# A change to a kernel

A Trainium2 kernel in raw Bass. Each change is traced through the code before it is run; then its result is given, and at the end why.

## The inputs

From the reference program:

~~~python
kernel_name = 'mk_sandwich_d1_jaxref_r4_3f0395'
_drawn_inputs = setup_inputs
def setup_inputs(seed: int=0):
    np.random.seed(seed)
    _w = jnp.asarray
    def _L0_attn_setup():
        import jax, jax.numpy as jnp
        import numpy as np
        D_MODEL = 256
        N_HEADS = 16
        D_HEAD = D_MODEL // N_HEADS
        SCALE = 1.0 / np.sqrt(D_HEAD).astype(np.float32)
        def _feature_map(x):
            return jax.nn.elu(x) + 1.0
        key = jax.random.key(seed)
        ks = jax.random.split(key, 7)
        b, s = (4, 512)
        w = 1.0 / np.sqrt(D_MODEL).astype(np.float32)
        return {'x': jax.random.normal(ks[0], (b, s, D_MODEL), dtype=jnp.float32), 'Wq': jax.random.normal(ks[1], (D_MODEL, D_MODEL), dtype=jnp.float32) * w, 'Wk': jax.random.normal(ks[2], (D_MODEL, D_MODEL), dtype=jnp.float32) * w, 'Wv': jax.random.normal(ks[3], (D_MODEL, D_MODEL), dtype=jnp.float32) * w, 'Wo': jax.random.normal(ks[4], (D_MODEL, D_MODEL), dtype=jnp.float32) * w, 'Wg': jax.random.normal(ks[5], (N_HEADS, D_MODEL), dtype=jnp.float32) * w, 'bg': jax.random.normal(ks[6], (N_HEADS,), dtype=jnp.float32) * 0.02}
    _L0_attn_in = _L0_attn_setup()
    def _L0_ffn_setup():
        import jax, jax.numpy as jnp
        import numpy as np
        EXPERTS = 8
        TOP_K = 2
        def swiglu(x, w1, w2, w3):
            h = x @ w1
            return h * jax.nn.sigmoid(h) * (x @ w2) @ w3
        key = jax.random.key(seed)
        ks = jax.random.split(key, 9)
        B, S, D = (4, 512, 256)
        H = 2 * D
        s = 0.02
        x = jax.random.normal(ks[0], (B, S, D), dtype=jnp.float32)
        gate_w = jax.random.normal(ks[1], (D, EXPERTS), dtype=jnp.float32) * s
        ew1 = jax.random.normal(ks[2], (EXPERTS, D, H), dtype=jnp.float32) * s
        ew2 = jax.random.normal(ks[3], (EXPERTS, D, H), dtype=jnp.float32) * s
        ew3 = jax.random.normal(ks[4], (EXPERTS, H, D), dtype=jnp.float32) * s
        sw1 = jax.random.normal(ks[5], (D, H), dtype=jnp.float32) * s
        sw2 = jax.random.normal(ks[6], (D, H), dtype=jnp.float32) * s
        sw3 = jax.random.normal(ks[7], (H, D), dtype=jnp.float32) * s
        return {'x': x, 'gate_w': gate_w, 'ew1': ew1, 'ew2': ew2, 'ew3': ew3, 'sw1': sw1, 'sw2': sw2, 'sw3': sw3}
    _L0_ffn_in = _L0_ffn_setup()
    _d = {'L0_attn_x': _L0_attn_in['x'], 'L0_attn_Wq': _L0_attn_in['Wq'], 'L0_attn_Wk': _L0_attn_in['Wk'], 'L0_attn_Wv': _L0_attn_in['Wv'], 'L0_attn_Wo': _L0_attn_in['Wo'], 'L0_attn_Wg': _L0_attn_in['Wg'], 'L0_attn_bg': _L0_attn_in['bg'], 'L0_ffn_gate_w': _L0_ffn_in['gate_w'], 'L0_ffn_ew1': _L0_ffn_in['ew1'], 'L0_ffn_ew2': _L0_ffn_in['ew2'], 'L0_ffn_ew3': _L0_ffn_in['ew3'], 'L0_ffn_sw1': _L0_ffn_in['sw1'], 'L0_ffn_sw2': _L0_ffn_in['sw2'], 'L0_ffn_sw3': _L0_ffn_in['sw3']}
    _x0 = _d['L0_attn_x']
    _d['L0_attn_x'] = jax.random.normal(jax.random.fold_in(jax.random.key(seed), 1), (2, 2048, 256), dtype=_x0.dtype)
    del _x0
    return _d
def setup_inputs(seed=0):
    import zlib
    import numpy as np
    out = dict(_drawn_inputs(seed))
    spreads = {}
    factors = {'L0_attn_bg': 2.829}
    for name, (base, spread) in spreads.items():
        noise = np.random.default_rng([zlib.crc32(name.encode()), seed]).standard_normal(out[name].shape)
        drawn = base * np.exp(spread * noise) if base else spread * noise
        out[name] = jnp.asarray(drawn.astype(out[name].dtype))
    for name, factor in factors.items():
        out[name] = (out[name] * factor).astype(out[name].dtype)
    return out
~~~

## The kernel

This version passes the check below. Parts that the changes do not touch are left out, as marked.

~~~python
from contextlib import ExitStack
import concourse.bass as bass
from concourse import mybir
ALU = mybir.AluOpType
ACT = mybir.ActivationFunctionType
F32 = mybir.dt.float32
F16 = mybir.dt.float16
BF16 = mybir.dt.bfloat16
U32 = mybir.dt.uint32
I32 = mybir.dt.int32
AX_X = mybir.AxisListType.X
RMAX = bass.bass_isa.ReduceOp.max
EPS = 1e-5
class Step:
    def __init__(self, half, side, kind=None):
        self.half, self.side, self.kind = half, side, kind
# ... lines 17 to 23 left out
    def index(self):
        return self.half * 2 + self.side
    @property
    def fixed(self):
        return isinstance(self.half, int)
def due(eng, sem, per, step, k):
# ... lines 30 to 32 left out
    eng.wait_ge(sem, n)
def due_dma(eng, sems, step, n=1):
    if step.fixed and step.half < 0:
        return
    eng.wait_ge(sems[step.side], (step.half + 1) * (16 * n))
def sandwich_kernel(nc, x, Wq, Wk, Wv, Wo, Wg, bg, gate_w, ew1, ew2, ew3, sw1, sw2, sw3, out):
    P = 128
    B, SEQ, D = x.shape
# ... lines 41 to 43 left out
    KC = D // P
    GH = P // DH
    GR = HEADS // GH
    SETH = 4
    NS = B * HEADS // SETH
    C = SEQ // P
    TOK = B * SEQ
    E = gate_w.shape[1]
    TOPK = 2
    H = ew1.shape[2]
    HC = H // P
    NE = E + 1
    HEAD = 6
    MW = KC * H
    CAP = TOK + P
# ... lines 59 to 61 left out
    RT = TOPK * TOK // P + E
# ... lines 63 to 69 left out
    with ctx:
        def sem(name):
            return ctx.enter_context(nc.semaphore(name))
        def sb(name, shape, dt=F32):
            return ctx.enter_context(nc.sbuf_tensor(name, shape, dt))
        xs_d = nc.dram_tensor("xs_scratch", [ROWS, D], F32).ap()
        ys_d = nc.dram_tensor("ys_scratch", [RT * P, D], F32).ap()
        x1_d = nc.dram_tensor("x1_scratch", [TOK, D], F32).ap()
        bank = [ctx.enter_context(nc.psum_tensor(f"bank{n}", [P, 512], F32)) for n in range(8)]
        W = sb("W", [P, NE, 3, MW])
        W16 = W[:].rearrange("p e m n -> p (e m n)").bitcast(F16).rearrange(
            "p (e m s n) -> p e m s n", e=NE, m=3, s=2)
        ident = sb("ident", [P, P])
        half_neg = sb("half_neg", [P, 2])
        wts_all = sb("wts_all", [P, C, B, TOPK])
        pos_all = sb("pos_all", [P, C, B * TOPK], U32)
        wmax = sb("wmax", [P, 2, NE])
        w_scale = sb("w_scale", [P, 3, NE])
        tab = sb("tab", [1, 2, RT], I32)
        choice_all = sb("choice_all", [P, C, B * TOPK])
        place_all = sb("place_all", [P, C, B * TOPK])
        iota8 = sb("iota8", [P, E])
        capoff = sb("capoff", [P, E])
        rowid = sb("rowid", [P, 1])
        total = sb("total", [P, E])
        pad_row = sb("pad_row", [P, E], U32)
        zrow = sb("zrow", [P, D])
# ... lines 97 to 102 stand in the diff
        dve_chain = sem("dve_chain")
        phase_a = ExitStack()
        def sa(name, shape, dt=F32):
            return phase_a.enter_context(nc.sbuf_tensor(name, shape, dt))
        late = W[:, HEAD:NE].rearrange("p e m n -> p (e m n)")
        taken = [0]
        def in_late(*shape):
# ... lines 110 to 113 left out
            assert taken[0] <= (NE - HEAD) * 3 * MW
# ... lines 115 to 121 left out
        wT = sa("wT", [P, 5, KC, D])
        gw = sa("gw", [P, KC, E])
# ... lines 124 to 132 left out
        x_in = [sa(f"x_in{n}", [P, B, D]) for n in range(2)]
        x_res = [sa(f"x_res{n}", [P, B, D]) for n in range(2)]
        st1 = sa("st1", [P, B, 6])
        mv1 = [sa(f"mv1_{n}", [P, B, 2]) for n in range(2)]
# ... lines 137 to 145 stand in the diff
        gT = sa("gT", [P, GR, B, P])
        ghi = sa("ghi", [P, GR, B, P], BF16)
        gt1 = sa("gt1", [P, GR, B, P])
        gr1 = sa("gr1", [P, GR, B, P])
        gparts = [sa(f"gparts{n}", [P, GR, B, P], BF16) for n in range(2)]
# ... lines 151 to 159 stand in the diff
        um = sa("um", [P, B, GR, P])
        state = sa("state", [P, B, GR, P])
        yT = [sa(f"yT{n}", [P, B, GR, P]) for n in range(2)]
        sto = sa("sto", [P, B, 6])
# ... lines 164 to 171 left out
        xn2T = sa("xn2T", [P, KC, B * P])
        lg = sa("lg", [P, B, E])
# ... lines 174 to 179 left out
        oh = sa("oh", [P, B, TOPK, E])
        chosen = sa("chosen", [P, B, E])
        csum = sa("csum", [P, E])
        slot = sa("slot", [P, B, E])
        posf = sa("posf", [P, B * TOPK])
        posi = [sa(f"posi{n}", [P, B * TOPK], U32) for n in range(2)]
        pA, pG, pY, pU, X0, X1 = bank[0:2], bank[2:4], bank[4], bank[5], bank[6], bank[7]
        names = ("wraw_loaded wT_done wT_ready xn_stats rstd1_ready xn_ready xT_done xnT_ready q_done rq_ready"
                 " eq_ready qT_ready k_done rk_ready ek_ready kT_ready g_done eg_ready g1_ready gT_ready ghi_ready"
                 " gpool gparts_ready gam_ready qg_ready qbd_ready v_done v_ready ktok_done gbc_done decay_ready"
# ... lines 190 to 192 left out
        S = {n: sem(n) for n in names}
        CONSTANTS = 24
        x_loaded = [sem(f"x_loaded{n}") for n in range(2)]
        xr_loaded = [sem(f"xr_loaded{n}") for n in range(2)]
        x1_stored = [sem(f"x1_stored{n}") for n in range(2)]
        xs_stored = [sem(f"xs_stored{n}") for n in range(2)]
        scattered = [sem(f"scattered{n}") for n in range(2)]
        s_total = sem("s_total")
        s_totals = sem("s_totals")
        s_pad = sem("s_pad_rows")
        s_padded = sem("s_padded")
        s_wmax = sem("s_wmax")
# ... lines 205 to 210 stand in the diff
        def settle(eng):
            eng.nop(nofuse=True)
        def free2(ap):
            return ap.rearrange("p a b -> p (a b)")
        def free3(ap):
            return ap.rearrange("p a b c -> p (a b c)")
        FIRST, LAST = -1, C
        LOOP = (3, C - 1)
        def run_bodies(eng, body):
            for i in range(FIRST, LOOP[0]):
                body(Step.of(i))
            with eng.Fori(LOOP[0] // 2, LOOP[1] // 2) as j:
                body(Step(j, 1))
                body(Step(j + 1, 0))
            for i in range(LOOP[1], LAST + 1):
                body(Step.of(i))
        def has(step):
            return not step.fixed or 0 <= step.index < C
        def sync_a(sp):
# ... lines 230 to 238 left out
            def body(i):
                a1, a3 = i + 1, i + -1
                if has(a1):
                    due(sp, S["xn_ready"], B, a1 + -2, B)
                    sp.dma_start(x_in[a1.side][:, :, :], x_by_step[a1.index]).then_inc(x_loaded[a1.side], 16)
                if has(a3):
                    due(sp, S["x1_ready"], 1, a3 + -2, 1)
                    sp.dma_start(x_res[a3.side][:, :, :], x_by_step[a3.index]).then_inc(xr_loaded[a3.side], 16)
                    due(sp, S["x1_ready"], 1, a3, 1)
                    sp.dma_start(x1_by_step[a3.index], x1[a3.side][:, :, :]).then_inc(x1_stored[a3.side], 16)
                    due(sp, S["xn2_ready"], B, a3, B)
                    sp.dma_start(xs_by_step[a3.index], xn2[a3.side][:, :, :]).then_inc(xs_stored[a3.side], 16)
            run_bodies(sp, body)
        def load_experts(act, first, end):
            for e in range(first, end):
                src = (ew1[e - 1], ew2[e - 1], ew3[e - 1]) if e else (sw1, sw2, sw3)
                for m in range(3):
                    act.dma_start(W[:, e, m, :].rearrange("p (c n) -> p c n", c=KC if m < 2 else HC),
                                  src[m].rearrange("(c p) n -> p c n", p=P)).then_inc(s_w[int(e >= HEAD)], 16)
        def scalar_a(act):
# ... lines 259 to 272 left out
            def body(i):
                a1, a2, a3 = i + 1, i, i + -1
                if has(a1):
                    due(act, S["xT_done"], 1, a1, 1)
                    due(act, S["v_done"], 1, a1 + -2, 1)
                    act.activation(free2(xnT[a1.side][:, :, :]), X1[:, :], ACT.Copy).then_inc(S["xnT_ready"], 1)
# ... lines 279 to 285 left out
                if has(a3):
                    due(act, S["xn2T_done"], 1, a3, 1)
                    due(act, S["gate_done"], 1, a3 + -1, 1)
                    act.activation(free2(xn2T[:, :, :]), X1[:, :], ACT.Copy).then_inc(S["xn2T_ready"], 1)
                if has(a1):
                    due(act, S["v_done"], 1, a1, 1)
                    due(act, S["U_done"], 1, a1 + -2, 1)
                    for b in range(B):
                        act.activation(vp[a1.side][:, b, :, DH:2 * DH],
                                       X0[:, b * D:(b + 1) * D].rearrange("p (h j) -> p h j", j=DH), ACT.Copy)\
# ... lines 296 to 298 left out
                    act.activation(free3(ghi[:, :, :, :]), free3(gT[:, :, :, :]), ACT.Copy)\
                       .then_inc(S["ghi_ready"], 1)
                if has(a3):
                    due(act, S["top_ready"], 1, a3, 1)
                    due(act, S["wts_ready"], 1, a3 + -1, 1)
                    act.activation(ew[:, :], dv[:, :], ACT.Exp).then_inc(S["ew_ready"], 1)
                if has(a2):
# ... lines 306 to 311 stand in the diff
            load_experts(act, HEAD, NE)
        def pool_a(pool):
            made = [0]
            def link(ins):
                made[0] += 1
                ins.then_inc(s_init, 1)
                pool.wait_ge(s_init, made[0])
# ... lines 319 to 329 left out
            link(pool.affine_select(out=sel[:, :, :], in_=sel[:, :, :], compare_op=ALU.is_ge, fill=0.0,
                                    base=0, pattern=[[-DH, GH], [0, P]], channel_multiplier=1))
            link(pool.affine_select(out=sel[:, :, :], in_=sel[:, :, :], compare_op=ALU.is_ge, fill=0.0,
# ... lines 333 to 349 left out
            def rstd(dst, mv, col, per, i, stats, ready, used):
                due(pool, S[stats], B, i, B)
                settle(pool)
                pool.tensor_scalar(ve[:, col, :], mv[:, :, 1], EPS, None, ALU.add).then_inc(S["pool_chain"], 1)
# ... lines 354 to 364 left out
            def body(i):
# ... lines 366 to 375 left out
                if has(a3):
                    due(pool, S["o_stats"], B, a3, B)
                    settle(pool)
                    pool.tensor_scalar(ve[:, 1, :], mvo[:, :, 1], EPS, None, ALU.add).then_inc(S["rstdo_ready"], 1)
# ... lines 380 to 387 left out
                    pool.tensor_tensor(free2(x1[a3.side][:, :, :]), free2(ln_o[:, :, :]),
                                       free2(x_res[a3.side][:, :, :]), ALU.add).then_inc(S["x1_ready"], 1)
                    due(pool, S["x1_stats"], B, a3, B)
                    settle(pool)
                    pool.tensor_scalar(ve[:, 2, :], mv2[:, :, 1], EPS, None, ALU.add).then_inc(S["rstd2_ready"], 1)
# ... lines 393 to 396 left out
                if has(a1):
# ... lines 398 to 400 left out
                    pool.tensor_scalar(free3(gt1[:, :, :, :]), free3(ghi[:, :, :, :]), part_mask[:, 0:1], None,
                                       ALU.mult).then_inc(S["gpool"], 1)
                    due(pool, S["gpool"], 4, a1, 1)
                    pool.tensor_tensor(free3(gr1[:, :, :, :]), free3(gT[:, :, :, :]), free3(gt1[:, :, :, :]),
                                       ALU.subtract).then_inc(S["gpool"], 1)
# ... lines 406 to 413 left out
                    pool.tensor_scalar(gt1[:, :, :, 1:P].rearrange("p g b t -> p (g b) t"),
                                       gp[:, :, :, 1:P].rearrange("p g b t -> p (g b) t"), part_mask[:, 1:2], None,
                                       ALU.mult).then_inc(S["gpool"], 1)
                    due(pool, S["gpool"], 4, a1, 4)
                    pool.tensor_tensor(gp[:, :, :, 1:P].rearrange("p g b t -> p (g b) t"),
                                       gr1[:, :, :, 1:P].rearrange("p g b t -> p (g b) t"),
                                       gt1[:, :, :, 1:P].rearrange("p g b t -> p (g b) t"), ALU.subtract)\
# ... lines 421 to 423 left out
                    pool.tensor_tensor(free3(qg[a1.side][:, :, :, :]), free3(qT[a1.side][:, :, :, :]),
                                       free3(gam[a1.side][:, :, :, :]), ALU.mult).then_inc(S["qg_ready"], 1)
                    block_diagonal(a1, 1)
                if has(a3):
                    due(pool, S["pos_ready"], 1, a3, 1)
                    due(pool, S["xn2_ready"], B, a3, B)
                    for b in range(B):
                        for k in range(TOPK):
                            settle(pool)
                            pool.indirect_dma_start(
# ... lines 434 to 440 stand in the diff
            pool.wait_ge(s_pad, 1)
            for e in range(E):
                settle(pool)
                pool.indirect_dma_start(xs_d[:, :], bass.IndirectOffsetOnAxis(ap=pad_row[:, e:e + 1], axis=0),
                                        zrow[:, :], None).then_inc(s_padded, 16)
        def tensor_a(pe):
# ... lines 447 to 449 left out
            for n in range(5):
                for k in range(KC):
# ... lines 452 to 457 left out
            def project(i, n, dst, done):
                for g in range(GR):
                    for k in range(KC):
                        last = mm(dst[:, g * B * P:(g + 1) * B * P], wT[:, n, k, g * P:(g + 1) * P],
                                  xnT[i.side][:, k, :], start=(k == 0), stop=(k == KC - 1))
# ... lines 463 to 499 left out
            def body(i):
# ... lines 501 to 563 left out
                if A1:
# ... lines 565 to 569 left out
                    last.then_inc(S["v_done"], 1)
# ... lines 571 to 605 left out
            pe.wait_ge(S["csum_ready"], 2 * C)
            pe.wait_ge(S["pos_ready"], C)
            mm(X1[:, 0:E], ones[:, :], csum[:, :], start=True, stop=True).then_inc(s_total, 1)
        def largest(first, end):
            late_ = int(first > 0)
            nc.vector.wait_ge(s_w[late_], 16 * 3 * (end - first))
            nc.vector.tensor_reduce(wmax[:, 0, first:end], W[:, first:end].rearrange("p e m n -> p e (m n)"), AX_X,
                                    ALU.max, apply_absolute_value=True).then_inc(s_wmax, 1)
        def scales(link, dve, first, end):
            V = nc.vector
            dve.wait_ge(s_wall, 1 + int(first > 0))
            at = slice(first, end)
            link(V.tensor_scalar(wmax[:, 0, at], wmax[:, 1, at], 1e-30, None, ALU.max))
            link(V.tensor_scalar(wmax[:, 1, at].bitcast(I32), wmax[:, 0, at].bitcast(I32), 0x7F800000, None,
                                 ALU.bitwise_and))
            link(V.tensor_scalar(w_scale[:, 0, at], wmax[:, 1, at], 4.0, None, ALU.mult))
            link(V.reciprocal(w_scale[:, 1, at], w_scale[:, 0, at]))
            link(V.tensor_tensor(w_scale[:, 2, at], w_scale[:, 0, at], w_scale[:, 0, at], ALU.mult))
            V.tensor_tensor(w_scale[:, 2, at], w_scale[:, 2, at], w_scale[:, 0, at], ALU.mult).then_inc(s_scale, 1)
        def vector_a(dve):
# ... lines 626 to 633 left out
            V.tensor_reduce(part_mask[:, :], tmp8[:, :, :], AX_X, ALU.add).then_inc(s_vinit, 1)
            dve.wait_ge(S["wraw_loaded"], 16 * (5 + 2 * GR))
            V.tensor_scalar(nbg[:, :], nbg[:, :], -1.0, None, ALU.mult).then_inc(s_vinit, 1)
# ... lines 637 to 639 left out
            chains = {n: sem(f"dve_{n}_chain") for n in ("s1", "so", "s2", "S", "top", "wt", "pos")}
# ... lines 641 to 651 left out
            def scan(i, s):
                due(dve, S["gbc_done"], NS, i, s + 1)
                due(dve, S["kd_ready"], NS, i, s - 1)
                V.tensor_tensor_scan(free2(decay[s % 2][:, :, :]), pG[s % 2][:, :], free2(diag4[:, :, :]), 0.0,
                                     ALU.mult, ALU.add).then_inc(S["decay_ready"], 1)
            def weigh(i, s):
# ... lines 658 to 661 left out
                V.tensor_tensor(free2(probs[s % 2][:, :, :]), pA[s % 2][:, :], free2(decay[s % 2][:, :, :]), ALU.mult)\
# ... lines 663 to 666 left out
                hs = slice(q * SETH * DH, (q + 1) * SETH * DH)
                V.tensor_tensor(kd[:, b, g, hs].rearrange("p (h d) -> p h d", d=DH),
                                pU[:, (b * GR + g) * P:(b * GR + g + 1) * P][:, hs].rearrange("p (h d) -> p h d", d=DH),
                                decay[s % 2][:, :, P - 1:P].broadcast_to([P, SETH, DH]), ALU.mult)\
                 .then_inc(S["kd_ready"], 1)
            def feature(i, src, ready, e_ready, dst, e):
                due(dve, S[e_ready], 1, i, 1)
                V.scalar_tensor_tensor(free3(dst[i.side][:, :, :, :]), src[:, :], 1.0, e[:, :], ALU.add, ALU.max)\
                 .then_inc(S[ready], 1)
# ... lines 676 to 681 stand in the diff
                    due(dve, S["ln_ready"], B, a3 + -1, B)
                    stat(a3, "so", [X0[:, b * D:(b + 1) * D] for b in range(B)], sto, mvo, "o_stats")
                if A1:
                    due_dma(dve, x_loaded, a1)
# ... lines 686 to 747 left out
                if A1:
                    due(dve, S["qg_ready"], 1, a1 + -2, 1)
                    for g in range(GR):
                        for b in range(B):
                            V.tensor_tensor_scan(gam[a1.side][:, g, b, :], gT[:, g, b, :], zeros[:, :], 1.0,
                                                 ALU.mult, ALU.add).then_inc(S["gam_ready"], 1)
                if A3:
                    due(dve, S["gate_done"], 1, a3, 1)
                    t = chains["top"]
                    V.tensor_copy(free2(lg[:, :, :]), X1[:, 0:B * E]).then_inc(t, 1)
# ... lines 758 to 766 left out
                    V.tensor_tensor(dv[:, :], mx[:, :, 1], mx[:, :, 0], ALU.subtract).then_inc(S["top_ready"], 1)
# ... lines 768 to 784 left out
                if A3:
                    c = chains["wt"]
                    due(dve, S["ew_ready"], 1, a3, 1)
                    V.tensor_scalar(wtmp[:, 0, :], ew[:, :], 1.0, None, ALU.add).then_inc(c, 1)
# ... lines 789 to 791 left out
                    V.tensor_copy(wts_all[:, bass.ds(a3.index, 1), :, 0], wtmp[:, 1, :].unsqueeze(1)).then_inc(c, 1)
                    V.tensor_tensor(wts_all[:, bass.ds(a3.index, 1), :, 1], wtmp[:, 1, :].unsqueeze(1),
                                    ew[:, :].unsqueeze(1), ALU.mult).then_inc(S["wts_ready"], 1)
                if A2:
                    weigh(a2, 7)
                if A3:
# ... lines 798 to 801 left out
                    V.tensor_tensor(slot[:, :, :], X1[:, B * E:2 * B * E].rearrange("p (b e) -> p b e", e=E),
                                    capoff[:, :].unsqueeze(1).broadcast_to([P, B, E]), ALU.add).then_inc(c, 1)
                    V.tensor_tensor(csum[:, :], csum[:, :], chosen[:, 0, :], ALU.add).then_inc(S["csum_ready"], 1)
                    due(dve, S["csum_ready"], 2, a3, 1)
                    V.tensor_tensor(csum[:, :], csum[:, :], chosen[:, 1, :], ALU.add).then_inc(S["csum_ready"], 1)
                    due(dve, c, N, a3, 1)
                    for b in range(B):
                        for k in range(TOPK):
                            V.tensor_tensor_reduce(out=oh[:, b, k, :], in0=oh[:, b, k, :], in1=slot[:, b, :],
                                                   scale=1.0, scalar=0.0, op0=ALU.mult, op1=ALU.add,
                                                   accum_out=posf[:, b * TOPK + k:b * TOPK + k + 1]).then_inc(c, 1)
                    due(dve, c, N, a3, 1 + B * TOPK)
                    due_dma(dve, scattered, a3 + -2, B * TOPK)
                    V.tensor_copy(place_all[:, bass.ds(a3.index, 1), :], posf[:, :].unsqueeze(1)).then_inc(c, 1)
                    V.tensor_copy(choice_all[:, bass.ds(a3.index, 1), :].rearrange("p c (b k) -> p (c b) k", b=B),
                                  mif[:, :, 0:TOPK]).then_inc(c, 1)
                    V.tensor_copy(posi[a3.side][:, :], posf[:, :]).then_inc(S["pos_ready"], 1)
                if A2:
# ... lines 820 to 822 left out
                    V.tensor_tensor(um[:, :, :, :].rearrange("p b g (h d) -> p (b g) h d", d=DH),
                                    pU[:, :].rearrange("p (a h d) -> p a h d", a=B * GR, d=DH),
                                    hmask[:, :].unsqueeze(1).unsqueeze(3).broadcast_to([P, B * GR, GH, DH]), ALU.mult)\
                     .then_inc(S["um_ready"], 1)
                    due(dve, S["um_ready"], 1, a2, 1)
                    due(dve, S["gam_ready"], GR * B, a2, GR * B)
                    for b in range(B):
                        for g in range(GR):
# ... lines 831 to 885 stand in the diff
        xl = [sc(f"xl{n}", [P, KC, P], F16) for n in range(2)]
        sl = [sc(f"sl{n}", [P, H]) for n in range(2)]
        gg = [sc(f"gg{n}", [P, H]) for n in range(2)]
        gh = [sc(f"gh{n}", [P, HC, P], F16) for n in range(2)]
        gl = [sc(f"gl{n}", [P, HC, P], F16) for n in range(2)]
        yo = [sc(f"yo{n}", [P, D]) for n in range(2)]
        ysh = sc("ysh", [P, ST, D])
        gi = [sc(f"gi{n}", [P, B * TOPK], U32) for n in range(2)]
        ya = [[[sc(f"ya{n}_{b}{k}", [P, D]) for k in range(TOPK)] for b in range(B)] for n in range(2)]
        cmb = [sc(f"cmb{n}", [P, B, D]) for n in range(2)]
        lnc = [sc(f"lnc{n}", [P, B, D]) for n in range(2)]
        x1c = W[:, 1:NE].rearrange("p e m n -> p (e m n)")[:, 0:B * C * D].rearrange(
            "p (b c d) -> p b c d", b=B, c=C)
        stc = [sc(f"stc{n}", [P, B, 6]) for n in range(2)]
        mvc = [sc(f"mvc{n}", [P, B, 2]) for n in range(2)]
        vec = [sc(f"vec{n}", [P, B]) for n in range(2)]
# ... lines 902 to 908 stand in the diff
        yo_stored = [sem(f"yo_stored{n}") for n in range(2)]
        namesC = "gi_ready mix1 mix2 stat1 stats_ready vare vare2 rstd_ready shift_ready lnc_ready oc_ready".split()
        U = {n: sem("c_" + n) for n in namesC}
        x1_loaded = [sem(f"x1_loaded{n}") for n in range(2)]
        ya_loaded = [sem(f"ya_loaded{n}") for n in range(2)]
        out_stored = sem("out_stored")
        HOOK = (EARLY // 4, EARLY // 2 - 1)
        MIX0 = RT + C + 3
        ENDS = MIX0 + C + 4
        def run_tiles(eng, body, largest_late=None, scale_late=None):
            def turns(first, end, kind):
                with eng.Fori(first, end) as j:
                    body(Step(j, 0, kind))
                    body(Step(j, 1, kind))
            def peeled(first, end):
                for t in range(first, end):
                    body(Step.of(t))
# ... lines 926 to 950 left out
        def expert_of(eng, t):
            if not is_routed(t):
                return bass.ds(0, 1)
            if t.fixed and t.index == EARLY:
                eng.wait_ge(s_tab, 1)
            return bass.ds(entry(eng, 0, t, E), 1)
        def sync_b(sp):
            for n in range(2):
                sp.wait_ge(xs_stored[n], 16 * C // 2)
            def body(t):
                if is_tile(t + 2):
                    u = t + 2
                    if is_routed(u):
                        if u.fixed and u.index == EARLY:
                            for n in range(2):
                                sp.wait_ge(scattered[n], 16 * B * TOPK * C // 2)
                            sp.wait_ge(s_padded, 16 * E)
                            sp.wait_ge(s_tab, 1)
                        e, row = entry(sp, 0, u, E), entry(sp, 1, u, SHARED - P)
                        sp.wait_ge(T["experts_split"], e)
# ... lines 971 to 974 left out
                    sp.dma_start(xt[t.side][:, :], xs_d[bass.ds(row, P), :]).then_inc(xt_loaded[t.side], 16)
                u = t + -2
                if is_tile(u) and is_routed(u):
                    due(sp, T["yo_ready"], 1, u, 1)
                    sp.dma_start(ys_d[bass.ds((u.index - EARLY) * P, P), :], yo[u.side][:, :])\
                      .then_inc(yo_stored[u.side], 16)
                c = t + -(MIX0 + 1)
                if c.fixed and c.index == 0:
                    sp.wait_ge(T["yo_ready"], T0)
                    for n in range(2):
                        sp.wait_ge(x1_stored[n], 16 * C // 2)
                if is_step(c) or is_step(c + -2):
                    due(sp, U["oc_ready"], 1, c + -2, 1)
                if is_step(c):
                    sp.dma_start(x1c[:, :, bass.ds(c.index, 1), :].rearrange("p b c d -> p (b c) d"),
                                 x1_by_step[c.index]).then_inc(x1_loaded[c.side], 16)
                if is_step(c + -2):
                    u = c + -2
                    sp.dma_start(out.rearrange("b (c p) d -> c p b d", p=P)[u.index],
                                 x1c[:, :, bass.ds(u.index, 1), :].rearrange("p b c d -> p (b c) d"))\
                      .then_inc(out_stored, 16)
            run_tiles(sp, body)
# ... lines 997 to 1003 stand in the diff
                    last = nc.tensor.transpose(pT[:, k * P:(k + 1) * P], xt[t.side][:, k * P:(k + 1) * P], ident[:, :])
                last.then_inc(T["xtT_done"], 1)
            def turn_g(t):
                due(pe, T["gg_ready"], 1, t, 1)
# ... lines 1008 to 1010 left out
            def hidden(t, e, m, dst, done, between=None):
                n = 0
                for k in range(KC):
                    if k == 1 and between is not None:
                        between()
                    for a, s in ((xh, 0), (xh, 1), (xl, 0)):
                        last = mm(dst[t.side][:, :], a[t.side][:, k, :],
                                  W16[:, e, m, s, k * H:(k + 1) * H], start=(n == 0), stop=(n == 3 * KC - 1))
# ... lines 1019 to 1035 left out
            def body(t):
                if t.fixed and t.index > NT + 1:
# ... lines 1038 to 1042 left out
                if is_tile(t):
                    due(pe, T["xl_ready"], 1, t, 1)
                    hidden(t, e, 0, pH1, "h1_done", between=lambda: transposes(t))
                else:
                    transposes(t)
                if is_tile(t):
                    hidden(t, e, 1, pH2, "h2_done")
                if is_tile(t + -2):
# ... lines 1051 to 1059 stand in the diff
                    due(act, T["ggT_done"], 1, u, 1)
                    due(act, T["y_done"], 1, u + -2, 1)
                    act.activation(gh[u.side][:, :, :].rearrange("p c t -> p (c t)"), pGT[:, :], ACT.Copy)\
                       .then_inc(T["gh_ready"], 1)
                if is_tile(t + 1):
                    u = t + 1
                    due(act, T["xtT_done"], 1, u, 1)
                    due(act, T["h2_done"], 1, u + -2, 1)
                    act.activation(xh[u.side][:, :, :].rearrange("p k t -> p (k t)"), pT[:, 0:D], ACT.Copy)\
                       .then_inc(T["xh_ready"], 1)
                if is_tile(t):
                    e = expert_of(act, t)
                    due(act, T["h1_done"], 1, t, 1)
                    due(act, T["gg_ready"], 1, t + -2, 1)
                    act.activation(sl[t.side][:, :], pH1[t.side][:, :], ACT.Silu, scale=w_scale[:, 0, e])\
# ... lines 1075 to 1083 left out
                if is_tile(t + -2):
# ... lines 1085 to 1090 left out
                    else:
                        dst = ysh[:, bass.ds(chunk(u), 1), :].rearrange("p a d -> p (a d)")
                    act.activation(dst, pYB[u.side][:, 0:D], ACT.Copy, scale=w_scale[:, 2, e])\
                       .then_inc(T["yo_ready"], 1)
            act.wait_ge(s_scale, 1)
# ... lines 1096 to 1114 stand in the diff
                due(dve, U["lnc_ready"], B, c + -2, B)
                for b in range(B):
                    V.scalar_tensor_tensor(cmb[c.side][:, b, :], ya[c.side][b][0][:, :],
                                           wts_all[:, bass.ds(c.index, 1), b, 0],
                                           ysh[:, bass.ds(c.index + b * C, 1), :].rearrange("p c d -> p (c d)"),
                                           ALU.mult, ALU.add).then_inc(U["mix1"], 1)
                for b in range(B):
                    due(dve, U["mix1"], B, c, b + 1)
                    V.scalar_tensor_tensor(cmb[c.side][:, b, :], ya[c.side][b][1][:, :],
                                           wts_all[:, bass.ds(c.index, 1), b, 1],
                                           cmb[c.side][:, b, :], ALU.mult, ALU.add).then_inc(U["mix2"], 1)
# ... lines 1126 to 1134 left out
            def residual(c):
# ... lines 1136 to 1138 left out
                V.tensor_tensor(x_, lnc[c.side][:, :, :], x_, ALU.add).then_inc(U["oc_ready"], 1)
            def body(t):
                if is_tile(t + -1):
# ... lines 1142 to 1144 left out
                    V.tensor_tensor(gl[u.side][:, :, :].rearrange("p c t -> p (c t)"), pGT[:, :],
                                    gh[u.side][:, :, :].rearrange("p c t -> p (c t)"), ALU.subtract)\
                     .then_inc(T["gl_ready"], 1)
                if is_tile(t + 1):
                    u = t + 1
                    due(dve, T["xh_ready"], 1, u, 1)
                    due(dve, T["h2_done"], 1, u + -2, 1)
                    V.tensor_tensor(xl[u.side][:, :, :].rearrange("p k t -> p (k t)"), pT[:, 0:D],
                                    xh[u.side][:, :, :].rearrange("p k t -> p (k t)"), ALU.subtract)\
                     .then_inc(T["xl_ready"], 1)
# ... lines 1155 to 1157 left out
                if is_tile(t):
                    e = expert_of(dve, t)
                    due(dve, T["silu_ready"], 1, t, 1)
                    due(dve, T["h2_done"], 1, t, 1)
                    due(dve, T["ggT_done"], 1, t + -2, 1)
                    V.scalar_tensor_tensor(gg[t.side][:, :], sl[t.side][:, :], w_scale[:, 1, e], pH2[t.side][:, :],
# ... lines 1164 to 1169 stand in the diff
            def split(e):
                whole = W[:, e].rearrange("p m n -> p (m n)")
                if e > 1:
                    pool.wait_ge(T["experts_split"], e - 1)
                pool.tensor_tensor(wtmp_p[:, :, :].rearrange("p m n -> p (m n)"), whole,
                                   w_scale[:, 1, e:e + 1].broadcast_to([P, 3 * MW]), ALU.mult).then_inc(T["pool_split"], 1)
                pool.wait_ge(T["pool_split"], 2 * e - 1)
                settle(pool)
                pool.tensor_copy(W16[:, e, :, 0, :], wtmp_p[:, :, :]).then_inc(T["pool_split"], 1)
                pool.wait_ge(T["pool_split"], 2 * e)
                pool.tensor_tensor(W16[:, e, :, 1, :], wtmp_p[:, :, :], W16[:, e, :, 0, :], ALU.subtract)\
                    .then_inc(T["experts_split"], 1)
            pool.wait_ge(s_scale, 1)
            split(1)
            pool.wait_ge(s_wmax, 2)
            pool.partition_all_reduce(wmax[:, 1, HEAD:NE], wmax[:, 0, HEAD:NE], P, RMAX).then_inc(s_wall, 1)
            for e in range(2, HEAD):
                split(e)
            pool.wait_ge(s_scale, 2)
            for e in range(HEAD, NE):
                split(e)
# ... lines 1191 to 1196 stand in the diff
                settle(pool)
                pool.tensor_copy(gi[c.side][:, :].unsqueeze(1), pos_all[:, bass.ds(c.index, 1), :])\
                    .then_inc(U["gi_ready"], 1)
                due(pool, U["gi_ready"], 1, c, 1)
                for b in range(B):
                    for k in range(TOPK):
                        settle(pool)
                        pool.indirect_dma_start(ya[c.side][b][k][:, :], None, ys_d[:, :], bass.IndirectOffsetOnAxis(
                            ap=gi[c.side][:, b * TOPK + k:b * TOPK + k + 1], axis=0)).then_inc(ya_loaded[c.side], 16)
            def rstd(c):
                due(pool, U["stats_ready"], B, c, B)
                settle(pool)
                pool.tensor_scalar(vec[c.side][:, :], mvc[c.side][:, :, 1], EPS, None, ALU.add).then_inc(U["vare"], 1)
# ... lines 1210 to 1214 left out
                pool.tensor_tensor(vec[c.side][:, :], mvc[c.side][:, :, 0], rsc[c.side][:, :], ALU.mult)\
# ... lines 1216 to 1220 left out
            def body(c):
# ... lines 1222 to 1276 left out
~~~

## The check

Each version is built for the chip and then run in the instruction-level simulator with its race detector on. The run must end, and the outputs must be finite and agree with the reference within bounds. A version can fail by a data race, a semaphore race, a deadlock, NaN or inf, wrong values, a read of memory that it has not written, or a refusal by the build. The simulator fills memory that was never written with NaN and refuses most reads of bytes that still belong to an earlier tile.

## Change 1, to the kernel above

~~~diff
--- before.py
+++ after.py
@@ -97,6 +97,10 @@
         tile_f = sb("tile_f", [1, RT])
         te = sb("te", [P, 5, E])
         te_i = sb("te_i", [P, E], I32)
+        tb = sb("tb", [1, 8, RT])
+        tg = sb("tg", [1, 2, RT, E])
+        found = sb("found", [P, C * B * TOPK, E])
+        wpart = sb("wpart", [P, HEAD, 3])
         s_w = [sem(f"s_w_loaded{n}") for n in range(2)]
         s_init = sem("s_init")
         s_vinit = sem("s_vinit")
@@ -137,9 +141,12 @@
         ve = sa("ve", [P, 3, B])
         rs1 = [sa(f"rs1_{n}", [P, B]) for n in range(2)]
         xn = sa("xn", [P, B, D])
-        xnT = [sa(f"xnT{n}", [P, KC, B * P]) for n in range(2)]
+        xnT_ = sa("xnT", [P, 2, KC, B * P])
+        xnT = [xnT_[:, n] for n in range(2)]
         rneg = sa("rneg", [P, GR * B * P])
-        ef = [sa(f"ef{n}", [P, GR * B * P]) for n in range(2)]
+        ef_ = sa("ef", [P, 2, GR * B * P])
+        ef = [ef_[:, n] for n in range(2)]
+        wtmp_b = [ef_[:, :, :].rearrange("p n t -> p (n t)"), xnT_[:, :, :, :].rearrange("p n k t -> p (n k t)")]
         qT = [sa(f"qT{n}", [P, GR, B, P]) for n in range(2)]
         kT = [sa(f"kT{n}", [P, GR, B, P]) for n in range(2)]
         eg = sa("eg", [P, GR, B, P])
@@ -151,9 +158,6 @@
         gam = [in_late(GR, B, P) for n in range(2)]
         qg = [in_late(GR, B, P) for n in range(2)]
         vp = [in_late(B, HEADS, VW) for n in range(2)]
-        tb = sa("tb", [1, 8, RT])
-        tg = sa("tg", [1, 2, RT, E])
-        found = sa("found", [P, C * B * TOPK, E])
         decay = [sa(f"decay{n}", [P, SETH, P]) for n in range(2)]
         probs = [sa(f"probs{n}", [P, SETH, P]) for n in range(2)]
         kd = sa("kd", [P, B, GR, P])
@@ -205,6 +209,9 @@
         s_wall = sem("s_wmax_all")
         s_scale = sem("s_scale")
         s_tab = sem("s_table")
+        s_wpart = sem("s_wmax_parts")
+        s_place = sem("s_place")
+        w_scaled, w_high, w_low = sem("w_scaled"), sem("w_high"), sem("w_low")
         x_by_step = x.rearrange("b (c p) d -> c p b d", p=P)
         x1_by_step = x1_d.rearrange("(b c p) d -> c p b d", b=B, p=P)
         xs_by_step = xs_d[SHARED:SHARED + TOK, :].rearrange("(b c p) d -> c p b d", b=B, p=P)
@@ -306,6 +313,10 @@
                     due(act, S["PV_done"], NS, a2, NS)
                     due(act, S["o_done"], 1, a2 + -2, 1)
                     act.activation(free3(yT[a2.side][:, :, :, :]), pY[:, :], ACT.Copy).then_inc(S["yT_ready"], 1)
+                if a2.fixed and a2.index == C - 1:
+                    for m in range(3):
+                        act.wait_ge(w_scaled, m + 1)
+                        act.activation(W16[:, 0, m, 0, :], wtmp_b[m % 2], ACT.Copy).then_inc(w_high, 1)
             run_bodies(act, body)
             act.wait_ge(S["U_done"], C)
             act.wait_ge(S["state_ready"], C * GR * B)
@@ -434,7 +445,7 @@
                                 xs_d[:, :], bass.IndirectOffsetOnAxis(
                                     ap=posi[a3.side][:, b * TOPK + k:b * TOPK + k + 1], axis=0),
                                 xn2[a3.side][:, b, :], None).then_inc(scattered[a3.side], 16)
-                if a3.fixed and a3.index == 1:
+                if i.fixed and i.index == C - 1:
                     pool.wait_ge(s_wmax, 1)
                     pool.partition_all_reduce(wmax[:, 1, 0:HEAD], wmax[:, 0, 0:HEAD], P, RMAX).then_inc(s_wall, 1)
             run_bodies(pool, body)
@@ -676,6 +687,8 @@
             def body(i):
                 a1, a2, a3 = i + 1, i, i + -1
                 A1, A2, A3 = has(a1), has(a2), has(a3)
+                if i.fixed and i.index == LOOP[1]:
+                    largest_of_parts()
                 if A3:
                     due(dve, S["o_done"], 1, a3, 1)
                     due(dve, S["rstdo_ready"], 2, a3 + -1, 1)
@@ -831,55 +844,53 @@
                             V.scalar_tensor_tensor(state[:, b, g, :], state[:, b, g, :],
                                                    gam[a2.side][:, g, b, P - 1:P], um[:, b, g, :],
                                                    ALU.mult, ALU.add).then_inc(S["state_ready"], 1)
-                if a3.fixed and a3.index == 1:
-                    largest(0, HEAD)
-            run_bodies(dve, body)
+                if a2.fixed and a2.index == C - 1:
+                    split_shared()
+                if not i.fixed:
+                    at = slice(0, 2) if i.side else slice(2, 3)
+                    e = bass.ds(i.half - (LOOP[0] + 1 - i.side) // 2, 1)
+                    V.tensor_reduce(wpart[:, e, at], W[:, e, at, :], AX_X, ALU.max, apply_absolute_value=True)\
+                     .then_inc(s_wpart, 1)
+                if i.fixed and i.index == LOOP[0] - 1:
+                    dve.wait_ge(s_w[0], 16 * 3 * HEAD)
             n = [0]
             def link(ins):
                 n[0] += 1
                 ins.then_inc(dve_chain, 1)
                 dve.wait_ge(dve_chain, n[0])
+            def largest_of_parts():
+                dve.wait_ge(s_wpart, 2 * HEAD)
+                V.tensor_reduce(wmax[:, 0, 0:HEAD], wpart[:, :, :], AX_X, ALU.max).then_inc(s_wmax, 1)
+            def split_shared():
+                scales(link, dve, 0, HEAD)
+                dve.wait_ge(s_scale, 1)
+                dve.wait_ge(S["v_done"], C)
+                dve.wait_ge(S["kT_ready"], C)
+                def scaled(m):
+                    if m >= 2:
+                        dve.wait_ge(w_low, m - 1)
+                    V.tensor_scalar(wtmp_b[m % 2], W[:, 0, m, :], w_scale[:, 1, 0:1], None, ALU.mult)\
+                     .then_inc(w_scaled, 1)
+                def low(m):
+                    dve.wait_ge(w_high, m + 1)
+                    V.tensor_tensor(W16[:, 0, m, 1, :], wtmp_b[m % 2], W16[:, 0, m, 0, :], ALU.subtract)\
+                     .then_inc(w_low, 1)
+                scaled(0)
+                scaled(1)
+                low(0)
+                scaled(2)
+                low(1)
+                low(2)
+            run_bodies(dve, body)
             dve.wait_ge(s_total, 1)
             link(V.tensor_copy(total[:, :], X1[:, 0:E]))
             link(V.tensor_tensor(slot[:, 0, :], total[:, :], capoff[:, :], ALU.add))
             link(V.tensor_scalar(slot[:, 1, :], slot[:, 0, :], rowid[:, :], None, ALU.add))
             V.tensor_copy(pad_row[:, :], slot[:, 1, :]).then_inc(s_pad, 1)
-            scales(link, dve, 0, HEAD)
-            link(V.tensor_scalar(te[:, 0, :], total[:, :], (P - 1) / 2.0, 1.0 / P, ALU.add, ALU.mult))
-            link(V.tensor_copy(te_i[:, :], te[:, 0, :]))
-            link(V.tensor_copy(te[:, 1, :], te_i[:, :]))
-            link(V.memset(te[:, 2, :], 0.0))
-            link(V.tensor_tensor_scan(te[:, 3, :], te[:, 1, :], te[:, 2, :], 0.0, ALU.add, ALU.add))
-            link(V.tensor_tensor(te[:, 0, :], te[:, 3, :], te[:, 1, :], ALU.subtract))
-            link(V.scalar_tensor_tensor(te[:, 4, :], te[:, 0, :], float(P), capoff[:, :], ALU.mult, ALU.subtract))
-            n_all = C * B * TOPK
-            link(V.tensor_tensor(found[:, :, :], choice_all[:, :, :].rearrange("p c n -> p (c n)").unsqueeze(2)
-                                 .broadcast_to([P, n_all, E]),
-                                 iota8[:, :].unsqueeze(1).broadcast_to([P, n_all, E]), ALU.is_equal))
-            link(V.tensor_tensor(found[:, :, :], found[:, :, :],
-                                 te[:, 4, :].unsqueeze(1).broadcast_to([P, n_all, E]), ALU.mult))
-            link(V.tensor_reduce(choice_all[:, :, :].rearrange("p c n -> p (c n)"), found[:, :, :], AX_X, ALU.add))
-            link(V.tensor_tensor(place_all[:, :, :], place_all[:, :, :], choice_all[:, :, :], ALU.add))
-            link(V.tensor_copy(pos_all[:, :, :], place_all[:, :, :]))
-            end, tiles = te[0:1, 3, :], te[0:1, 1, :]
-            link(V.tensor_tensor(tg[:, 0], tile_f[:, :].unsqueeze(2).broadcast_to([1, RT, E]),
-                                 end.unsqueeze(1).broadcast_to([1, RT, E]), ALU.is_ge))
-            link(V.tensor_reduce(tb[:, 0, :], tg[:, 0], AX_X, ALU.add))
-            link(V.tensor_tensor(tg[:, 1], tg[:, 0], tiles.unsqueeze(1).broadcast_to([1, RT, E]), ALU.mult))
-            link(V.tensor_reduce(tb[:, 1, :], tg[:, 1], AX_X, ALU.add))
-            link(V.tensor_tensor(tb[:, 2, :], tile_f[:, :], tb[:, 1, :], ALU.subtract))
-            link(V.tensor_scalar(tb[:, 3, :], tb[:, 0, :], float(CAP), None, ALU.mult))
-            link(V.scalar_tensor_tensor(tb[:, 4, :], tb[:, 2, :], float(P), tb[:, 3, :], ALU.mult, ALU.add))
-            link(V.tensor_scalar(tb[:, 5, :], tb[:, 0, :], float(E), None, ALU.is_lt))
-            link(V.tensor_tensor(tb[:, 6, :], tb[:, 4, :], tb[:, 5, :], ALU.mult))
-            link(V.tensor_scalar(tb[:, 0, :], tb[:, 0, :], float(E - 1), 1.0, ALU.min, ALU.add))
-            link(V.tensor_copy(tab[:, 0, :], tb[:, 0, :]))
-            V.tensor_copy(tab[:, 1, :], tb[:, 6, :]).then_inc(s_tab, 1)
         phase_a.close()
         phase_b = ExitStack()
         def sc(name, shape, dt=F32):
             return phase_b.enter_context(nc.sbuf_tensor(name, shape, dt))
-        wtmp_b = [sc(f"wtmp_b{n}", [P, MW]) for n in range(2)]
         wtmp_p = sc("wtmp_p", [P, 3, MW])
         xt = [sc(f"xt{n}", [P, D]) for n in range(2)]
         xh = [sc(f"xh{n}", [P, KC, P], F16) for n in range(2)]
@@ -902,7 +913,7 @@
         rsc = [sc(f"rsc{n}", [P, B]) for n in range(2)]
         shiftc = [sc(f"shiftc{n}", [P, B]) for n in range(2)]
         pT, pH1, pH2, pGT, pYB = bank[0], bank[1:3], bank[3:5], bank[5], bank[6:8]
-        namesB = ("late_chain pool_split experts_split w_scaled w_high w_low xtT_done xh_ready xl_ready h1_done h2_done"
+        namesB = ("late_chain pool_split experts_split xtT_done xh_ready xl_ready h1_done h2_done"
                   " silu_ready gg_ready ggT_done gh_ready gl_ready y_done yo_ready").split()
         T = {n: sem("b_" + n) for n in namesB}
         xt_loaded = [sem(f"xt_loaded{n}") for n in range(2)]
@@ -997,7 +1008,7 @@
             sp.wait_ge(out_stored, 16 * C)
         def tensor_b(pe):
             mm = nc.tensor.matmul
-            pe.wait_ge(T["w_low"], 3)
+            pe.wait_ge(w_low, 3)
             def turn_x(t):
                 due_dma(pe, xt_loaded, t)
                 for k in range(KC):
@@ -1051,9 +1062,6 @@
                     project(t + -2, e_before)
             run_tiles(pe, body)
         def scalar_b(act):
-            for m in range(3):
-                act.wait_ge(T["w_scaled"], m + 1)
-                act.activation(W16[:, 0, m, 0, :], wtmp_b[m % 2][:, :], ACT.Copy).then_inc(T["w_high"], 1)
             def body(t):
                 if is_tile(t + -1):
                     u = t + -1
@@ -1096,19 +1104,46 @@
             run_tiles(act, body)
         def vector_b(dve):
             V = nc.vector
-            dve.wait_ge(s_scale, 1)
-            for m in range(3):
-                V.tensor_scalar(wtmp_b[m % 2][:, :], W[:, 0, m, :], w_scale[:, 1, 0:1], None, ALU.mult)\
-                 .then_inc(T["w_scaled"], 1)
-                dve.wait_ge(T["w_high"], m + 1)
-                dve.wait_ge(T["w_scaled"], m + 1)
-                V.tensor_tensor(W16[:, 0, m, 1, :], wtmp_b[m % 2][:, :], W16[:, 0, m, 0, :], ALU.subtract)\
-                 .then_inc(T["w_low"], 1)
             n = [0]
             def link(ins):
                 n[0] += 1
                 ins.then_inc(T["late_chain"], 1)
                 dve.wait_ge(T["late_chain"], n[0])
+            def tiles_of_experts():
+                link(V.tensor_scalar(te[:, 0, :], total[:, :], (P - 1) / 2.0, 1.0 / P, ALU.add, ALU.mult))
+                link(V.tensor_copy(te_i[:, :], te[:, 0, :]))
+                link(V.tensor_copy(te[:, 1, :], te_i[:, :]))
+                link(V.memset(te[:, 2, :], 0.0))
+                link(V.tensor_tensor_scan(te[:, 3, :], te[:, 1, :], te[:, 2, :], 0.0, ALU.add, ALU.add))
+                link(V.tensor_tensor(te[:, 0, :], te[:, 3, :], te[:, 1, :], ALU.subtract))
+                link(V.scalar_tensor_tensor(te[:, 4, :], te[:, 0, :], float(P), capoff[:, :], ALU.mult, ALU.subtract))
+            def expert_of_tiles():
+                end, tiles = te[0:1, 3, :], te[0:1, 1, :]
+                link(V.tensor_tensor(tg[:, 0], tile_f[:, :].unsqueeze(2).broadcast_to([1, RT, E]),
+                                     end.unsqueeze(1).broadcast_to([1, RT, E]), ALU.is_ge))
+                link(V.tensor_reduce(tb[:, 0, :], tg[:, 0], AX_X, ALU.add))
+                link(V.tensor_tensor(tg[:, 1], tg[:, 0], tiles.unsqueeze(1).broadcast_to([1, RT, E]), ALU.mult))
+                link(V.tensor_reduce(tb[:, 1, :], tg[:, 1], AX_X, ALU.add))
+            def rows_of_tiles():
+                link(V.tensor_tensor(tb[:, 2, :], tile_f[:, :], tb[:, 1, :], ALU.subtract))
+                link(V.tensor_scalar(tb[:, 3, :], tb[:, 0, :], float(CAP), None, ALU.mult))
+                link(V.scalar_tensor_tensor(tb[:, 4, :], tb[:, 2, :], float(P), tb[:, 3, :], ALU.mult, ALU.add))
+                link(V.tensor_scalar(tb[:, 5, :], tb[:, 0, :], float(E), None, ALU.is_lt))
+                link(V.tensor_tensor(tb[:, 6, :], tb[:, 4, :], tb[:, 5, :], ALU.mult))
+                link(V.tensor_scalar(tb[:, 0, :], tb[:, 0, :], float(E - 1), 1.0, ALU.min, ALU.add))
+                link(V.tensor_copy(tab[:, 0, :], tb[:, 0, :]))
+                V.tensor_copy(tab[:, 1, :], tb[:, 6, :]).then_inc(s_tab, 1)
+            def rows_of_choices():
+                n_all = C * B * TOPK
+                link(V.tensor_tensor(found[:, :, :], choice_all[:, :, :].rearrange("p c n -> p (c n)").unsqueeze(2)
+                                     .broadcast_to([P, n_all, E]),
+                                     iota8[:, :].unsqueeze(1).broadcast_to([P, n_all, E]), ALU.is_equal))
+                link(V.tensor_tensor(found[:, :, :], found[:, :, :],
+                                     te[:, 4, :].unsqueeze(1).broadcast_to([P, n_all, E]), ALU.mult))
+                link(V.tensor_reduce(choice_all[:, :, :].rearrange("p c n -> p (c n)"), found[:, :, :], AX_X, ALU.add))
+                link(V.tensor_tensor(place_all[:, :, :], place_all[:, :, :], choice_all[:, :, :], ALU.add))
+                V.tensor_copy(pos_all[:, :, :], place_all[:, :, :]).then_inc(s_place, 1)
+            table = {0: tiles_of_experts, 1: expert_of_tiles, 2: rows_of_tiles, 3: rows_of_choices}
             def mix(c):
                 due_dma(dve, ya_loaded, c, B * TOPK)
                 due(dve, T["yo_ready"], 1, c + (RT + C), 1)
@@ -1164,6 +1199,8 @@
                                            ALU.mult, ALU.mult).then_inc(T["gg_ready"], 1)
                 if is_step(c):
                     mix(c)
+                if t.fixed and t.index in table:
+                    table[t.index]()
             run_tiles(dve, body, largest_late=lambda: largest(HEAD, NE),
                       scale_late=lambda: scales(link, dve, HEAD, NE))
         def pool_b(pool):
@@ -1191,6 +1228,7 @@
         def pool_c(pool):
             for n in range(2):
                 pool.wait_ge(yo_stored[n], 16 * RT // 2)
+            pool.wait_ge(s_place, 1)
             def gather(c):
                 due_dma(pool, ya_loaded, c + -2, B * TOPK)
                 due(pool, U["mix2"], B, c + -2, B)
~~~

### Trace

**Step 1. Hunks in order.**
- Persistent `tb`, `tg`, `found` move out of phase A; `wpart` [P,6,3] is new.
- `xnT` and `ef` become halves of single tensors, and `wtmp_b` aliases them.
- The phase-A `tb`/`tg`/`found` are removed.
- Semaphores `s_wpart`, `s_place`, `w_scaled`, `w_high`, `w_low` are created at top level.
- Scalar: three Copy activations run at the end of body 15.
- Pool: the reduction of `wmax` moves from body 2 to body 15.
- Vector: partial maxima in the loop, `largest_of_parts` at the start of body 15, `split_shared` at its end. The table code leaves phase A.
- Phase B: `wtmp_b` is gone, along with the splitting in `scalar_b` and `vector_b`. `table` runs at t = 0..3, and `pool_c` waits `s_place`.

**Step 2. Shapes and alias sizes.** B=2, D=256, KC=2, GR=2, H=512, MW=1024, C=16, E=8, NE=9, RT=72. `ef_` holds 2·512=1024 floats and `xnT_` holds 2·2·256=1024. Each equals MW, so `wtmp_b[m % 2]` matches `W[:, 0, m, :]`. `ef_[:, n]` keeps shape [P,512] and `xnT_[:, n]` keeps [P,KC,256], so users such as `xnT[i.side][:, k, :]` stay valid.

**Step 3. Do the partial maxima cover all of W[0:6]?** `run_bodies` peels -1..2, loops j=1..6, then peels 15 and 16. For side 1, half=j and e=j-(4-1)//2=j-1. For side 0, half=j+1 and e=j+1-2=j-1. The first trip gives e=0, a middle trip (j=4) gives 3, and the last gives 5. Side 1 writes columns 0:2 and side 0 writes column 2:3, so all 18 entries are written. `s_wpart` reaches 12, which is `2 * HEAD`. The input [P,1,2,MW] reduces over X to [P,1,2], both in SBUF.

**Step 4. Loads before the reads.** At the end of body 2, `dve.wait_ge(s_w[0], 16 * 3 * HEAD)` waits for 288, at the place where `largest(0, HEAD)` used to wait. Body 3 is the first reader.

**Step 5. Can body 15 deadlock?** The vector queue raises `s_wmax` at the start of body 15. Pool waits for it after its own body 15, then raises `s_wall`. The vector queue waits for `s_wall` only after finishing its body 15. Pool's printed waits there concern step 14 and earlier ones, fed by bodies already issued. Scalar reaches its copies after `PV_done` of step 15, whose last `weigh(a2, 7)` is issued before `split_shared`. No printed wait needs vector body 16. `largest_of_parts`, `split_shared` and `link` are defined before `run_bodies(dve, body)`, so no name is unbound.

**Step 6. Are the aliases free?** The last `xnT` use is the projection at a1=15 in body 14. `v_done` is the same guard that scalar uses before rewriting `xnT`, and matmuls complete in program order; `dve.wait_ge(S["v_done"], C)` asks for 16. For `ef`, scalar writes are followed by `feature`, which waits for `e_ready`, reads on the vector queue and raises `kT_ready`. The wait for 16 follows the last k feature. The exact calls assigning `ef[0]` and `ef[1]` are left out. The printed routine puts the reader on the vector queue, and no a1 work exists in bodies 15 and 16.

**Step 7. The split itself.** `scaled(0)` and `scaled(1)` use different buffers. Scalar waits 1, 2, 3 on `w_scaled`, raised only by the vector queue. It writes the low half of W[0,m]'s bytes after the read of W[0,m] is complete. `low(m)` waits `w_high >= m+1`.

Does dropping the explicit `w_scaled` wait expose a same-engine read-after-write, which the Trainium skill's VectorE page says the DRAIN does not make safe? Scalar raised `w_high` only after `w_scaled >= m+1`, so that wait carries the order. `scaled(2)` rewrites buffer 0 after `w_low >= 1`; both `low(0)` and the scalar copy have then read it. `low(1)` and `low(2)` wait 2 and 3. Every count has one issuing engine. Earlier reductions of W[0] are ordered by the `s_wpart` wait.

**Step 8. Scales.** `scales` uses `link` with `dve_chain` 1..5, then `s_scale`; the vector queue waits for it. After the loop `link` continues from 6 on the same list `n`. `s_wall` counts 1 then 2, as before.

**Step 9. `s_scale` is now early. Who relied on its lateness?** Pool's `split(1)` writes `wtmp_p`, now first in phase B and over `wT`. Pool first passes `pool.wait_ge(s_pad, 1)`, which follows `s_total`, the last phase-A matmul. W[1] was read by the maxima before the scale existed. Closed.

PE's `w_low` wait is met earlier, but its program order puts the total matmul first. That matmul follows `csum_ready` 32 and `pos_ready` 16. Bank 7 is read by `total` while early PE work goes to banks 0 and upwards; `pYB` needs hidden products that need vector phase-B output, hence after `total`.

**Step 10. Scalar's removed waits.** The former `w_scaled` waits held scalar until the vector queue entered phase B. Now its first `xh` write waits for `xtT_done`, behind the total matmul. The vector tail still reads `slot`, a phase-A tensor near the end of that space, while `xh` lies about 14 KiB in. Further scalar writes need `xl_ready`.

The `xt` load waits only for `xs_stored` and now lands at about 12–14 KiB, where left-out constants may sit. Whether a block boundary separates the phases is in left-out lines, so no fault can be asserted.

**Step 11. Phase B space.** Persistent additions are 2304+4608+2048+72=9032 bytes; `wtmp_b` frees 8192. Printed phase B is about 80 KB beside roughly 123.5 KB persistent, so near 204 KB against about 212,800. Phase A gains only 72 bytes.

**Step 12. The table.** `total`, `te`, `tile_f`, `iota8`, `choice_all` and `place_all` are persistent. The order te, then tb[0..1], then tb[2..6] and `tab`, then `found` preserves all dependencies, each linked through `late_chain`. `choice_all` writes precede `pos_ready`, which orders them through `s_total`. Readers of `tab` wait for `s_tab` at EARLY, after t=2. `pos_all` is now guarded by `s_place`. Are t=0..3 all peeled? The lines of `run_tiles` are left out. Conditions such as `is_tile(t + -2)` and `due(..., u + -2, ...)` suggest a peel through 3, but do not prove it.

**Step 13. Weighing.** No printed line yields a failure. The riskiest new access is the vector write into `xnT_`/`ef_` during phase A, closed by `dve.wait_ge(S["v_done"], C)` and `dve.wait_ge(S["kT_ready"], C)`. What remains is the shifted `xt` overlap and the peel extent, both in unseen lines. The forecast is a pass.

Verdict before the run: it passes the check (chance of passing: 77 in 100).

### Result

The version passed the check.

## Why change 1 passed

A near version deadlocked:

~~~text
DeadlockException: Deadlock detected!
simulate(): machine quiescent with 17 timeline(s) still parked — deadlock:
  core 0 I-161: parked on SemWait { wait: SyncWait { sync_type: semaphore, id: 148, ant_name: Some("x1_ready"), wait_mode: sem_ge_imm, wait_value: Some(16), wait_reg: None }, receive_overhead_ns: 0 }
  core 0 I-2361: parked on SemWait { wait: SyncWait { sync_type: semaphore, id: 177, ant_name: Some("s_wmax"), wait_mode: sem_ge_imm, wait_value: Some(1), wait_reg: None }, receive_overhead_ns: 35 }
[cut]
~~~

From that version to this one:

~~~diff
--- before.py
+++ after.py
@@ -688,4 +688,6 @@
                 a1, a2, a3 = i + 1, i, i + -1
                 A1, A2, A3 = has(a1), has(a2), has(a3)
+                if i.fixed and i.index == LOOP[1]:
+                    largest_of_parts()
                 if A3:
                     due(dve, S["o_done"], 1, a3, 1)
@@ -852,6 +854,4 @@
                 if i.fixed and i.index == LOOP[0] - 1:
                     dve.wait_ge(s_w[0], 16 * 3 * HEAD)
-                if i.fixed and i.index == LOOP[1]:
-                    largest_of_parts()
             n = [0]
             def link(ins):
~~~

In body 15 two queues, Vector and Pool, depend on each other in three steps. Vector raises `s_wmax` in `largest_of_parts()`. Pool, at the end of its body 15, passes `pool.wait_ge(s_wmax, 1)` and raises `s_wall`. Vector's `split_shared()` then passes `dve.wait_ge(s_wall, 1 + int(first > 0))` inside `scales`.

The rule comes from the code: an increment issued on an engine's queue behind a wait that depends on it can never happen. This version obeys it because `if i.fixed and i.index == LOOP[1]:` followed by `largest_of_parts()` opens body 15.

In the near version the same call stood after `split_shared()`. Vector stopped at the `s_wall` wait with its `s_wmax` increment still unissued. I-2361, parked on `s_wmax` at 1, is likely Pool's wait. I-161, parked on `x1_ready` at 16, is likely the sync queue's store of step 15. It is downstream: Pool's body 16 would supply that sixteenth increment. The cut message does not print Vector's own wait.

The aliased buffers are guarded by `dve.wait_ge(S["v_done"], C)` and `dve.wait_ge(S["kT_ready"], C)`. Each partial maximum is complete because the loop covers experts 0 to 5, giving 12 increments against `s_wpart` at `2 * HEAD`.

The trace in hindsight. The forecast was right. Step 5 decided it: it placed `largest_of_parts` at the start of body 15, ahead of the `s_wall` wait, which is exactly the order the near version broke. Steps 6 and 7 close the aliases and the split.

Steps 6, 9, 10 and 12 rested partly on left-out lines: the `ef` calls, the layout ahead of `wT`, any boundary between phases and the peel in `run_tiles`. The pass shows no simulator fault at the `xt` overlap, and the table ran in a usable order; it settles nothing about the chip.

To carry over. When a reduction and its consumer are moved into the same loop body and the result goes through another engine, check that the increment feeding that engine is issued before the wait on its reply.
